# A change to a kernel

A Trainium2 kernel in raw Bass. Each change is traced through the code before it is run; then its result is given, and at the end why.

## The inputs

The reference program's inputs, by name, type and shape:

~~~text
x: float32 [4, 1024, 256]
ctx_768: float32 [4, 77, 192]
L0_xattn_Wq: float32 [256, 512]
L0_xattn_Wk: float32 [192, 512]
L0_xattn_Wv: float32 [192, 512]
L0_xattn_Wo: float32 [512, 256]
L0_xattn_bo: float32 [256]
L0_ffn_gate_w: float32 [256, 8]
L0_ffn_w1: float32 [8, 256, 1024]
L0_ffn_b1: float32 [8, 1024]
L0_ffn_w2: float32 [8, 1024, 256]
L0_ffn_b2: float32 [8, 256]
L1_xattn_Wq: float32 [256, 1024]
L1_xattn_Wk: float32 [192, 1024]
L1_xattn_Wv: float32 [192, 1024]
L1_xattn_Wo: float32 [1024, 256]
L1_xattn_bo: float32 [256]
L1_ffn_Wg: float32 [256, 16]
L1_ffn_bg: float32 [16]
L1_ffn_w1: float32 [16, 256, 256]
L1_ffn_b1: float32 [16, 1]
L1_ffn_w2: float32 [16, 256, 256]
L1_ffn_b2: float32 [16, 1]
L1_ffn_w3: float32 [16, 256, 256]
L1_ffn_b3: float32 [16, 1]
~~~

## The kernel

This version passes the check below. Parts that the changes do not touch are left out, as marked.

~~~python
from contextlib import ExitStack
import concourse.bass as bass
from concourse import mybir
F32 = mybir.dt.float32
F32R = mybir.dt.float32r
U32 = mybir.dt.uint32
ALU = mybir.AluOpType
ACT = mybir.ActivationFunctionType
AX_X = mybir.AxisListType.X
P = 128
B, S, D = 4, 1024, 256
KD = D // P
NT = S // P
NC, DC = 77, 192
CH = DC // 2
DH = 64
GH = 8
GP = GH // 2
GW = GH * NC
HALF = GW // 2
NCH = -(-GW // P)
PW = NCH * P
E0, F0, TOPK0 = 8, 1024, 2
FT = F0 // P
CHK = 512
NCK = S // CHK
TPC = CHK // P
# ... lines 28 to 30 left out
class Program:
    def __init__(self, nc, ctx):
        self.nc, self.ctx = nc, ctx
        self.bank = [ctx.enter_context(nc.psum_tensor(f"bank{i}", [P, 512], F32)) for i in range(8)]
        self.x = self.sb("x_res", [P, B * NT, D])
        self.mean = self.sb("mean", [P, B * NT])
        self.rstd = self.sb("rstd", [P, B * NT])
        self.ident = self.sb("ident", [P, P])
        self.route_w = self.sb("route_w", [P, B, TOPK0])
        self.route_i = self.sb("route_i", [P, B, 8], U32)
        self.ffn_bias = self.sb("ffn_bias", [P, B, D])
# ... lines 42 to 44 left out
    def wait_apart(self, engine, sem, value):
        engine.wait_ge(sem, value)
        spare = self.carry[:, self.carries:self.carries + 1]
        if engine is self.nc.vector:
            engine.memset(spare, 0.0)
        else:
            engine.tensor_tensor(spare, self.one[:], self.one[:], ALU.mult)
        self.carries += 1
    def sb(self, name, shape, dt=F32):
        return self.ctx.enter_context(self.nc.sbuf_tensor(name, shape, dt))
    def sem(self, name):
        return self.ctx.enter_context(self.nc.semaphore(name))
def load_phase(pr, x_in, ident_in):
    nc = pr.nc
    with ExitStack() as ctx:
        stats = ctx.enter_context(nc.sbuf_tensor("ld_stats", [P, B, NT, 6], F32))
        mv = ctx.enter_context(nc.sbuf_tensor("ld_mv", [P, B, NT, 2], F32))
        ve = ctx.enter_context(nc.sbuf_tensor("ld_ve", [P, B, NT], F32))
        power = ctx.enter_context(nc.sbuf_tensor("ld_power", [P, NT], F32))
        batch_in = [pr.sem(f"ld_batch_in{b}") for b in range(B)]
        ident_ready = pr.sem("ld_ident_in")
        stats_done = pr.sem("ld_stats_done")
        mv_done = pr.sem("ld_mv_done")
        ve_done = pr.sem("ld_ve_done")
        power_set = pr.sem("ld_power_set")
# ... lines 70 to 103 left out
def attention_phase(pr, name, heads, ctxT_in, wqT_in, wk_in, wv_in, wo_in, bo_in):
# ... lines 105 to 108 left out
    UB = 2 * NT
    PREPS = NT * (2 // groups)
    AHEAD = 2
    LAG_T, LAG_AV, LAG_RES, LAG_ST, LAG_AG, LAG_FIN = 2, 3, 4, 6, 8, 9
    STEPS = UB + LAG_FIN + 1
    n = name
    def place(it, k):
        shift, kk = divmod(k, UB)
# ... lines 117 to 122 left out
    with ExitStack() as ctx:
        def sb(nm, shape, dt=F32):
            return ctx.enter_context(nc.sbuf_tensor(f"{n}.{nm}", shape, dt))
        def sem(nm):
            return pr.sem(f"{n}_{nm}")
# ... lines 128 to 138 left out
        xT_hi = sb("xT_hi", [P, KD, S], F32R)
        xT_lo = sb("xT_lo", [P, KD, S], F32R)
        ER = 4
# ... lines 142 to 149 left out
        stats = sb("stats", [P, NT, 6])
        mv = sb("mv", [P, 2, NT, 2])
        ve = sb("ve", [P, 2, NT])
        power = sb("power", [P, NT])
# ... lines 154 to 158 left out
        zeroed, power_set = sem("zeroed"), sem("power_set")
        misc_written, misc_hi, misc_free = sem("misc_written"), sem("misc_hi"), sem("misc_free")
        vdiag_ready = sem("vdiag_ready")
        xn_ready, bo_added = sem("xn_ready"), sem("bo_added")
# ... lines 163 to 166 left out
        ve_done = sem("ve_done")
# ... lines 168 to 170 left out
        CPB = 4
# ... lines 172 to 192 left out
        def bodies_of(engine, body):
            body(0, first=True, last=bodies == 1)
            if bodies > 3:
                with engine.Fori(1, bodies - 1) as it:
                    body(it, first=False, last=False)
            elif bodies == 3:
                body(1, first=False, last=False)
            if bodies > 1:
                body(bodies - 1, first=False, last=True)
# ... lines 202 to 224 left out
        def _(pe):
            pe.wait_ge(proj_in, 48)
            for j in range(2 * pairs):
# ... lines 228 to 230 left out
                for c in range(2):
                    mm = pe.matmul(pr.bank[j % 4][:, 0:B * NC], w[:, c, :], cT[:, c, :], start=(c == 0), stop=(c == 1))
                mm.then_inc(proj_done, 1)
            pe.wait_ge(proj_copied, 2 * pairs)
            pe.wait_ge(weights_in, 48)
            def setup(it, q, j):
                b, p, g = pass_of(it, q)
                if j < 2 * KD:
                    odd, kd = divmod(j, KD)
                    lo = DH * odd
                    for pair in range(GP):
                        mm = pe.matmul(misc_bank[:, bass.ts(pair, NC)], wqT[lo:lo + DH, g * GP + pair, bass.ts(kd, P)],
                                       kb[lo:lo + DH, pair, :], start=True, stop=True)
                else:
                    c0, m = V_USES[j - 2 * KD]
                    for c in range(c0, c0 + m):
                        inside = [h for h in range(GP) if h * 2 * NC < (c + 1) * P and (h + 1) * 2 * NC > c * P]
                        for h in inside:
                            mm = pe.matmul(misc_bank[:, bass.ts(c - c0, D)], vdiag[:, h * PW + c * P:h * PW + c * P + P],
                                           wo[:, g * GP + h, :], start=(h == inside[0]), stop=(h == inside[-1]))
                return mm
            def prep(it, k):
                for kd in range(KD):
                    mm = pe.transpose(misc_bank[:, bass.ts(kd, P)], xn[:, k % 2, bass.ts(kd, P)], pr.ident[:])
                return mm
            def misc(it, at, use):
                if use[0] == "prep":
                    pe.wait_ge(xn_ready, prep_count(it, use[1]) + 1)
# ... lines 259 to 261 left out
                (prep(it, use[1]) if use[0] == "prep" else setup(it, use[1], use[2])).then_inc(misc_written, 1)
            def scores(it, k, ready):
# ... lines 264 to 267 left out
                for half in range(2):
                    i = 0
                    for kd in range(KD):
                        for xt, gm in ((xT_hi, g_hi), (xT_lo, g_hi), (xT_hi, g_lo)):
                            mm = pe.matmul(score_bank[k % 2][half][:, 0:HALF], xt[:, kd, bass.ts(t, P)],
                                           gm[:, p, kd, bass.ts(half, HALF)], start=(i == 0), stop=(i == 3 * KD - 1))
                            i += 1
                mm.then_inc(sc_done, 1)
            def probs_transpose(it, k):
# ... lines 277 to 279 left out
                for c in range(NCH):
                    bk = probT_bank[c // CPB]
                    mm = pe.transpose(bk[:, bass.ts(c % CPB, P)], ex[:, k % ER, bass.ts(c, P)], pr.ident[:])
                mm.then_inc(tr_done, 1)
            def attend(it, k):
# ... lines 285 to 289 left out
                for c in range(NCH):
                    for pt, vm in ((pT_hi, v_hi), (pT_lo, v_hi), (pT_hi, v_lo)):
                        mm = pe.matmul(av_bank[:, 0:D], pt[:, k % 2, bass.ts(c, P)], vm[:, p, c, :],
                                       start=(i == 0), stop=(i == 3 * NCH - 1))
                        i += 1
                mm.then_inc(av_done, 1)
            for at, use in enumerate(FIRST_USES):
                misc(0, at, use)
            def body(it, first, last):
                uses = numbered(it, last)
                done = len(FIRST_USES) + it * PER_BODY
                for k in range(STEPS if last else UB):
                    if k < UB:
                        for at, use in uses[k][:1]:
                            misc(it, at, use)
                        scores(it, k, done)
                        for at, use in uses[k][1:]:
                            misc(it, at, use)
                        done = done + len(uses[k])
                    if (k >= LAG_T or not first) and k < UB + LAG_T:
                        probs_transpose(it, k - LAG_T)
                    if (k >= LAG_AV or not first) and k < UB + LAG_AV:
                        attend(it, k - LAG_AV)
            bodies_of(pe, body)
        @block.scalar
        def _(act):
            for j in range(2 * pairs):
                act.wait_ge(proj_done, j + 1)
                dst = (kT if j < pairs else vT)[:, j % pairs, :]
                act.activation(dst, pr.bank[j % 4][:, 0:B * NC], ACT.Copy).then_inc(proj_copied, 1)
# ... lines 320 to 351 left out
            def body(it, first, last):
                uses = numbered(it, last)
                for k in range(UB + LAG_T if last else UB):
                    if k < UB:
                        for at, use in uses[k]:
                            misc(it, at, use)
                    if k >= LAG_T or not first:
                        probT_copy(it, k - LAG_T)
                    if k < UB:
                        exp(it, k)
            bodies_of(act, body)
        @block.vector
        def _(dve):
            dve.memset(vdiag[:], 0.0).then_inc(zeroed, 1)
            dve.memset(ex[:, :, GW:PW], 0.0).then_inc(zeroed, 1)
            dve.sem_inc(sub_done, 2)
            dve.sem_inc(tr_done, ER)
            dve.sem_inc(av_done, 2)
            dve.sem_inc(pT_copied, 1)
            dve.sem_inc(res_done, 1)
            dve.sem_inc(misc_free, 1)
# ... lines 373 to 381 left out
            def misc(it, at, use):
                if use[0] == "prep":
                    cols = bass.ts(use[1] % NT, P)
# ... lines 385 to 403 left out
            def normalise(it, k, at):
                b, _, t = place(it, k)
                dve.wait_ge(misc_written, at)
                dve.tensor_scalar(xn[:, k % 2, :], pr.x[:, b * NT + t, :], pr.mean[:, bass.ds(b * NT + t, 1)],
                                  pr.rstd[:, bass.ds(b * NT + t, 1)], ALU.subtract, ALU.mult).then_inc(xn_ready, 1)
# ... lines 409 to 426 left out
            def exp_sum(it, k):
                u = it * UB + k
                dve.wait_ge(exp_done, u + 1)
                dve.tensor_reduce(sm[:, k % 2, :], ex[:, k % ER, 0:GW].rearrange("p (h j) -> p h j", h=GH),
                                  AX_X, ALU.add).then_inc(sum_done, 1)
# ... lines 432 to 435 left out
            def residual(it, k):
                u = it * UB + k
                b, _, t = place(it, k)
                dve.wait_ge(av_done, u + 3)
                if prep_due(k):
                    dve.wait_ge(bo_added, prep_count(it, k) + 1)
                xt = pr.x[:, b * NT + t, :]
                dve.tensor_tensor(xt, xt, av_bank[:, 0:D], ALU.add).then_inc(res_done, 1)
            def finishes(k):
                return groups == 1 or k % UB >= NT
            def tile_stats(it, k):
                b, _, t = place(it, k)
                dve.bn_stats(stats[:, t, :], pr.x[:, b * NT + t, :])
# ... lines 449 to 451 left out
            def batch_mean(it, k):
                b, p, _ = place(it, k)
                dve.tensor_copy(pr.mean[:, bass.ts(b, NT)], mv[:, p, :, 0])
                dve.tensor_scalar(ve[:, p, :], mv[:, p, :, 1], EPS, None, ALU.add).then_inc(ve_done, 1)
# ... lines 456 to 462 left out
            def body(it, first, last):
                uses = numbered(it, last)
                done = len(FIRST_USES) + it * PER_BODY
                for k in range(STEPS if last else UB):
                    if (k >= LAG_ST or not first) and finishes(k - LAG_ST) and k < UB + LAG_ST:
                        if k >= UB + LAG_RES:
                            pr.wait_apart(dve, res_done, it * UB + k - LAG_ST + 2)
                        tile_stats(it, k - LAG_ST)
                    if (k >= LAG_AG or not first) and finishes(k - LAG_AG) and k < UB + LAG_AG:
                        if k >= UB + LAG_RES:
                            dve.drain()
                        tile_mean(it, k - LAG_AG)
                    if (k >= LAG_FIN or not first) and finishes(k - LAG_FIN) and (k - LAG_FIN) % NT == NT - 1:
                        if k >= UB + LAG_RES:
                            dve.drain()
                        batch_mean(it, k - LAG_FIN)
                    if prep_due(k + AHEAD + 1) and not (last and k + AHEAD + 1 >= UB):
                        normalise(it, k + AHEAD + 1, done)
                    if (k >= LAG_RES or not first) and k < UB + LAG_RES:
                        residual(it, k - LAG_RES)
                    if k < UB:
                        for at, use in uses[k][:1]:
                            misc(it, at, use)
                        score_max(it, k)
                    if (k >= 1 or not first) and k <= UB:
                        exp_sum(it, k - 1)
                    if k < UB:
                        for at, use in uses[k][1:]:
                            misc(it, at, use)
                    if (k >= 1 or not first) and k <= UB:
                        exp_rec(it, k - 1)
                    if k < UB:
                        score_sub(it, k)
                        done = done + len(uses[k])
                        if k % NT == NT - 1 and not last:
                            place_kv(it, k // NT + 2, done)
            bodies_of(dve, body)
        @block.gpsimd
        def _(pool):
            pool.memset(power[:], -0.5).then_inc(power_set, 1)
            pool.wait_ge(power_set, 1)
# ... lines 504 to 515 left out
            def add_bo(it, k):
                b, _, t = place(it, k)
                pr.wait_apart(pool, xn_ready, prep_count(it, k) + 1)
                xt = pr.x[:, b * NT + t, :]
                pool.tensor_tensor(xt, xt, bo[:], ALU.add).then_inc(bo_added, 1)
            def rstd(it, k):
                b, p, _ = place(it, k)
                count = it * (2 // groups) + (k // NT if groups == 1 else k // UB) + 1
                pr.wait_apart(pool, ve_done, count)
                pool.tensor_tensor(pr.rstd[:, bass.ts(b, NT)], ve[:, p, :], power[:], ALU.pow)
            for k in range(AHEAD):
                add_bo(0, k)
            def body(it, first, last):
                for k in range(STEPS if last else UB):
                    if (k >= 1 or not first) and k <= UB:
                        normalise_probs(it, k - 1)
                    if (k >= LAG_T or not first) and k < UB + LAG_T:
                        probT_lo(it, k - LAG_T)
                    if k < UB and prep_due(k + AHEAD) and not (last and k + AHEAD >= UB):
                        add_bo(it, k + AHEAD)
                    if (k >= LAG_FIN or not first) and (groups == 1 or (k - LAG_FIN) % UB >= NT) and (k - LAG_FIN) % NT == NT - 1:
                        rstd(it, k - LAG_FIN)
            bodies_of(pool, body)
def router_phase(pr, gate_in, b2_in, iota_in):
    nc = pr.nc
    with ExitStack() as ctx:
        def sb(nm, shape, dt=F32):
            return ctx.enter_context(nc.sbuf_tensor(f"rt.{nm}", shape, dt))
        def sem(nm):
            return pr.sem(f"rt_{nm}")
        XR = 4
# ... lines 547 to 566 left out
        xn_ready, summed = sem("xn_ready"), sem("summed")
# ... lines 568 to 580 left out
        def _(pe):
            pe.wait_ge(ones_set, 1)
            for b in range(B):
                for t in range(NT):
                    i = b * NT + t
                    pe.wait_ge(xn_ready, i + 1)
                    for kd in range(KD):
                        mm = pe.matmul(mean_bank[:, b * KD + kd:b * KD + kd + 1], xn[:, i % XR, bass.ts(kd, P)], ones[:],
                                       start=(i == 0 and kd == 0), stop=(t == NT - 1), skip_group_check=True)
                    mm.then_inc(summed, 1)
            pe.wait_ge(mean_copied, 1)
            pe.wait_ge(const_in, 48)
            for b in range(B):
                for kd in range(KD):
                    mm = pe.matmul(logit_bank[:, bass.ts(b, E0)], meanT[:, b, kd, :], gate[:, kd, :],
                                   start=(kd == 0), stop=(kd == KD - 1))
            mm.then_inc(logits_done, 1)
            pe.wait_ge(step, STEPS)
            for b in range(B):
                mm = pe.transpose(comb_bank[0:E0, bass.ts(b, P)], comb[:, b, :], pr.ident[:])
            mm.then_inc(combT_done, 1)
            pe.wait_ge(combT_copied, 1)
            for b in range(B):
                mm = pe.matmul(bias_bank[b // 2][:, bass.ts(b % 2, D)], combT[:, b, :], b2[:], start=True, stop=True)
            mm.then_inc(bias_done, 1)
        @block.vector
        def _(dve):
            dve.memset(ones[:], 1.0).then_inc(ones_set, 1)
            for i in range(B * NT):
                if i >= XR:
                    dve.wait_ge(summed, i - XR + 1)
                dve.tensor_scalar(xn[:, i % XR, :], pr.x[:, i, :], pr.mean[:, i:i + 1], pr.rstd[:, i:i + 1],
                                  ALU.subtract, ALU.mult).then_inc(xn_ready, 1)
# ... lines 614 to 626 left out
            then(dve.tensor_reduce(neg[:], lg, AX_X, ALU.max))
            then(dve.tensor_tensor(ez[:], lg, each(neg[:]), ALU.subtract))
            dve.wait_ge(exp_done, 1)
            then(dve.tensor_reduce(tot[:], ez[:], AX_X, ALU.add))
            then(dve.reciprocal(rtot[:], tot[:]))
            then(dve.tensor_tensor(probs[:], ez[:], each(rtot[:]), ALU.mult))
            for b in range(B):
                then(dve.max(top[:, b, :], probs[:, b, :]))
                then(dve.max_index(pr.route_i[:, b, :], top[:, b, :], probs[:, b, :]))
            then(dve.tensor_copy(topi[:], pr.route_i[:]))
            then(dve.tensor_tensor(pair[:], top[:, :, 0], top[:, :, 1], ALU.add))
            then(dve.reciprocal(rpair[:], pair[:]))
            dve.tensor_tensor(pr.route_w[:], top[:, :, 0:TOPK0], rpair[:].unsqueeze(2).to_broadcast([P, B, TOPK0]),
                              ALU.mult).then_inc(bias_done, 2)
            dve.wait_ge(bias_done, 2)
            for b in range(B):
                dve.tensor_scalar(hit[:, b, 0, :], iota[:], topi[:, b, 0:1], pr.route_w[:, b, 0:1], ALU.is_equal, ALU.mult)
                then(dve.tensor_scalar(hit[:, b, 1, :], iota[:], topi[:, b, 1:2], pr.route_w[:, b, 1:2],
                                       ALU.is_equal, ALU.mult))
                then(dve.tensor_tensor(comb[:, b, :], hit[:, b, 0, :], hit[:, b, 1, :], ALU.add))
            assert count[0] == STEPS, count
            dve.wait_ge(combT_done, 1)
            dve.tensor_copy(combT[:].rearrange("e b p -> e (b p)"), comb_bank[0:E0, 0:B * P]).then_inc(combT_copied, 1)
            dve.wait_ge(bias_done, 3)
            for h in range(2):
                dve.tensor_copy(pr.ffn_bias[:, 2 * h:2 * h + 2, :].rearrange("p b d -> p (b d)"), bias_bank[h][:])
        @block.scalar
        def _(act):
            act.wait_ge(step, 2)
            act.activation(ez[:], ez[:], ACT.Exp).then_inc(exp_done, 1)
        @block.gpsimd
        def _(pool):
            pass
# ... lines 660 to 670 stand in the diff
        def sem(nm):
            return pr.sem(f"f0_{nm}")
        raw = sb("raw", [P, WC])
        w_hi = sb("w_hi", [P, JOBS, WC], F32R)
        w_lo = sb("w_lo", [P, JOBS, WC], F32R)
        b1 = sb("b1", [P, JOBS, FT])
        xT_hi = sb("xT_hi", [P, KD, S], F32R)
# ... lines 678 to 695 stand in the diff
        block = ctx.enter_context(nc.Block())
        def w1_of(w, j, kd, f):
# ... lines 698 to 717 stand in the diff
                pe.wait_ge(xn_ready, b * NT + t + 1)
                pe.wait_ge(xT_lo_done, b * NT + t + 1)
                for kd in range(KD):
# ... lines 721 to 732 stand in the diff
                        mm = pe.matmul(h_bank[i % 2][:], w1_of(wt, j, kd, f), xt[:, kd, bass.ts(c, CHK)],
                                       start=(n == 0), stop=(n == 3 * KD - 1))
# ... lines 735 to 867 stand in the diff
    ER = 32
    WC = 3 * KD * D
    GT = Q * P
    with ExitStack() as outer:
        def osb(nm, shape, dt=F32):
            return outer.enter_context(nc.sbuf_tensor(f"f1.{nm}", shape, dt))
        rows = osb("rows", [P, Q, E1], U32)
        gatew = osb("gatew", [P, Q, E1])
        with ExitStack() as ctx:
            def sb(nm, shape, dt=F32):
                return ctx.enter_context(nc.sbuf_tensor(f"f1c.{nm}", shape, dt))
            def sem(nm):
                return pr.sem(f"f1c_{nm}")
            XR = 8
            xn = sb("xn", [P, XR, D])
            xT = sb("xT", [P, 2, KD, CHK])
            wg = sb("wg", [P, KD, ER])
            bg = sb("bg", [P, 1])
            lg = sb("lg", [P, S])
            ex = sb("ex", [P, S])
            vals = sb("vals", [P, K1])
            idx = sb("idx", [P, K1], U32)
            first_row = sb("first_row", [P, 1])
            nmax = sb("nmax", [P, 1])
            tot = sb("tot", [P, 1])
            rtot = sb("rtot", [P, 1])
            idxf = sb("idxf", [P, 2, K1])
            ev = sb("ev", [P, K1])
            pv = sb("pv", [P, 2, K1])
            const_in, row_set = sem("const_in"), sem("row_set")
            xn_ready, xn_sent = sem("xn_ready"), [sem(f"xn_sent{i}") for i in range(XR)]
            tr_done, xT_copied, logits_done = sem("tr_done"), sem("xT_copied"), sem("logits_done")
# ... lines 900 to 903 left out
            t_bank = [pr.bank[2], pr.bank[3]]
            i_bank, v_bank = pr.bank[4], pr.bank[5]
            NCH8 = B * NCK
            block = ctx.enter_context(nc.Block())
            @block.sync
            def _(sp):
# ... lines 910 to 914 left out
                for i in range(B * NT):
                    sp.wait_ge(xn_ready, i + 1)
# ... lines 917 to 921 left out
            def _(pe):
                pe.wait_ge(const_in, 32)
                for i in range(B * NT):
                    pe.wait_ge(xn_ready, i + 1)
                    if i >= 2:
                        pe.wait_ge(xT_copied, i - 1)
                    for kd in range(KD):
                        mm = pe.transpose(t_bank[i % 2][:, bass.ts(kd, P)], xn[:, i % XR, bass.ts(kd, P)], pr.ident[:])
                    mm.then_inc(tr_done, 1)
                    if i % TPC == TPC - 1:
                        c = i // TPC
                        b, half = c // NCK, c % NCK
                        pe.wait_ge(xT_copied, i + 1)
                        for kd in range(KD):
                            mm = pe.matmul(lg_bank[half][ER * b:ER * b + ER, :], wg[:, kd, :], xT[:, c % 2, kd, :],
                                           start=(kd == 0), stop=(kd == KD - 1))
                        mm.then_inc(logits_done, 1)
# ... lines 939 to 943 left out
            def _(act):
                for i in range(B * NT):
                    act.wait_ge(tr_done, i + 1)
                    c, t = divmod(i, TPC)
                    if t == 0 and c >= 2:
                        act.wait_ge(logits_done, c - 1)
                    act.activation(xT[:, c % 2, :, bass.ts(t, P)],
                                   t_bank[i % 2][:, 0:D].rearrange("p (k t) -> p k t", k=KD), ACT.Copy).then_inc(xT_copied, 1)
# ... lines 952 to 956 left out
            def _(dve):
                for b in range(B):
                    dve.memset(first_row[ER * b:ER * b + ER, :], float(b * S)).then_inc(row_set, 1)
                for i in range(B * NT):
# ... lines 961 to 963 left out
                    dve.tensor_scalar(xn[:, i % XR, :], pr.x[:, i, :], pr.mean[:, i:i + 1], pr.rstd[:, i:i + 1],
                                      ALU.subtract, ALU.mult).then_inc(xn_ready, 1)
# ... lines 966 to 971 left out
                for half in range(2):
                    ins = dve.tensor_scalar(lg[:, bass.ts(half, CHK)], lg_bank[half][:], bg[:, 0:1], None, ALU.add)
                then(ins)
                for r in range(K1 // 8):
                    cols = bass.ts(r, 8)
                    then(dve.max(vals[:, cols], lg[:]))
                    if r == 0:
                        dve.tensor_scalar(nmax[:], vals[:, 0:1], -1.0, None, ALU.mult).then_inc(nmax_done, 1)
                    dve.max_index(idx[:, cols], vals[:, cols], lg[:])
                    if r == 0:
                        dve.wait_ge(exp_done, 1)
                    if r < K1 // 8 - 1:
                        then(dve.match_replace(lg[:], vals[:, cols], lg[:], LOWEST))
                then(dve.tensor_copy(ex[:, 0:1], tot[:]))
                dve.wait_ge(row_set, B)
                for a in range(2):
                    ins = dve.tensor_scalar(idxf[:, a, :], idx[:], first_row[:, 0:1], None, ALU.add)
                ins.then_inc(idx_ready, 1)
                dve.sem_inc(ev_done, 1)
# ... lines 991 to 1003 left out
        with ExitStack() as ctx:
            def sb(nm, shape, dt=F32):
                return ctx.enter_context(nc.sbuf_tensor(f"f1.{nm}", shape, dt))
            def sem(nm):
                return pr.sem(f"f1_{nm}")
            raw = sb("raw", [P, 2, WC])
            w_hi = sb("w_hi", [P, 2, WC], F32R)
            w_lo = sb("w_lo", [P, 2, WC], F32R)
# ... lines 1012 to 1022 left out
            raw_in = [sem("raw_in0"), sem("raw_in1")]
# ... lines 1024 to 1028 left out
            h_done, relu_done, h_hi, h_lo = sem("h_done"), sem("relu_done"), sem("h_hi"), sem("h_lo")
            y_done, y_out_ready = sem("y_done"), sem("y_out_ready")
            added = [sem(f"added{q}") for q in range(Q)]
            t_bank = [pr.bank[0], pr.bank[1]]
            h_bank = [pr.bank[2], pr.bank[3]]
            y_bank = [pr.bank[4], pr.bank[5]]
            block = ctx.enter_context(nc.Block())
            PAIRS = E1 // 2
            def w_of(w, s, layer, kd, cols):
                base = (layer * KD + kd) * D
                return w[:, s, base + cols.start:base + cols.stop]
            @block.sync
            def _(sp):
                for n, bi in enumerate((b1_in, b2_in, b3_in)):
                    sp.dma_start(bias[:, n, :], bi.to_broadcast([P, E1])).then_inc(bias_in, 16)
                with sp.Fori(0, PAIRS) as it:
                    for s in range(2):
                        sp.wait_ge(w_lo_done, it * 2 + s + 1)
                        for n, w in enumerate((w1_in, w2_in, w3_in)):
                            sp.dma_start(raw[:, s, bass.ts(n, KD * D)].rearrange("p (c o) -> p c o", c=KD),
                                         w[bass.ds(it * 2 + s, 1)].rearrange("e (c p) o -> p (e c) o", p=P)).then_inc(raw_in[s], 16)
                for s in range(2):
                    sp.wait_ge(raw_in[s], 48 * PAIRS)
                sp.wait_ge(bias_in, 48)
            @block.gpsimd
            def _(pool):
                def fetch(it, s):
                    e = it * 2 + s
                    pr.wait_apart(pool, in_T, e + 1)
                    pool.tensor_copy(cur_in[:, s, :], rows[:, :, bass.ds(e, 1)].rearrange("p q o -> p (q o)")).then_inc(cur_set, 1)
# ... lines 1059 to 1062 left out
                def add_out(it, s):
                    e = it * 2 + s
                    pool.tensor_copy(cur_out[:, s, :], rows[:, :, bass.ds(e, 1)].rearrange("p q o -> p (q o)")).then_inc(cur_out_set, 1)
                    pr.wait_apart(pool, cur_out_set, e + 1)
                    pr.wait_apart(pool, y_out_ready, e + 3)
                    for q in range(Q):
                        pool.indirect_dma_start(y_out.rearrange("b s d -> (b s) d"),
                                                bass.IndirectOffsetOnAxis(ap=cur_out[:, s, q:q + 1], axis=0),
                                                yo[:, s, q, :], None, compute_op=ALU.add).then_inc(added[q], 16)
                    for q in range(Q):
                        pr.wait_apart(pool, added[q], e * 16 + 16)
                    pool.sem_inc(yo_free, 1)
                pool.sem_inc(in_T, 2)
                pool.sem_inc(yo_free, 2)
# ... lines 1077 to 1086 left out
            def _(pe):
                def turn(it, s):
# ... lines 1089 to 1092 left out
                    for kd in range(KD):
                        for q in range(Q):
                            mm = pe.transpose(t_bank[s][:, kd * GT + q * P:kd * GT + q * P + P],
                                              xg[:, s, q, bass.ts(kd, P)], pr.ident[:])
                    mm.then_inc(in_T, 1)
                def layer(it, s, n):
# ... lines 1099 to 1102 left out
                    else:
                        pe.wait_ge(h_lo, it * 4 + (n - 1) * 2 + s + 1)
                    for m in range(KD):
                        i = 0
                        for kd in range(KD):
                            for wt, at in ((w_hi, a_hi), (w_hi, a_lo), (w_lo, a_hi)):
                                mm = pe.matmul(h_bank[s][:, bass.ts(m, GT)],
# ... lines 1110 to 1112 left out
                    mm.then_inc(h_done, 1)
                def last(it, s):
                    e = it * 2 + s
                    pe.wait_ge(h_lo, it * 4 + 2 + s + 1)
                    pe.wait_ge(y_out_ready, e + 1)
                    for q in range(Q):
                        i = 0
                        for kd in range(KD):
                            for wt, at in ((w_hi, a_hi), (w_hi, a_lo), (w_lo, a_hi)):
                                mm = pe.matmul(y_bank[s][:, bass.ts(q, D)], at[:, s, kd, bass.ts(q, P)],
                                               w_of(wt, s, 2, kd, slice(0, D)), start=(i == 0), stop=(i == 3 * KD - 1))
                                i += 1
                    mm.then_inc(y_done, 1)
# ... lines 1126 to 1134 left out
            def _(act):
                def split_weights(it, s):
                    act.wait_ge(raw_in[s], it * 48 + 48)
                    act.wait_ge(y_done, it * 2 + s + 1)
                    act.activation(w_hi[:, s, :], raw[:, s, :], ACT.Copy).then_inc(w_hi_done, 1)
                def input_hi(it, s):
                    act.wait_ge(in_T, it * 2 + s + 3)
                    act.activation(a_hi[:, s, :, :].rearrange("p c t -> p (c t)"), t_bank[s][:], ACT.Copy).then_inc(in_hi, 1)
                def relu(it, s, n):
# ... lines 1144 to 1148 left out
                    act.activation(a_hi[:, s, :, :].rearrange("p c t -> p (c t)"), act_f[:, s, :], ACT.Copy).then_inc(h_hi, 1)
# ... lines 1150 to 1161 left out
            def _(dve):
                dve.sem_inc(w_lo_done, 2)
                dve.sem_inc(in_lo, 2)
                dve.sem_inc(y_done, 2)
                dve.sem_inc(y_out_ready, 2)
                dve.wait_ge(bias_in, 48)
                with dve.Fori(0, PAIRS) as it:
                    pr.wait_apart(dve, y_out_ready, it * 2 + 2)
                    dve.tensor_copy(bias_now[:, :, 0:3], bias[:, :, bass.ds(it * 2, 2)].rearrange("p n s -> p s n")).then_inc(bias_set, 1)
# ... lines 1171 to 1180 left out
                    for n in range(2):
                        for s in range(2):
                            dve.wait_ge(h_hi, it * 4 + n * 2 + s + 1)
                            dve.tensor_tensor(a_lo[:, s, :, :].rearrange("p c t -> p (c t)"), act_f[:, s, :],
                                              a_hi[:, s, :, :].bitcast(F32).rearrange("p c t -> p (c t)"),
                                              ALU.subtract).then_inc(h_lo, 1)
# ... lines 1187 to 1193 left out
def build(nc, x_in, ident_in, iota_in, ctxT_in, a0, gate_in, f0, a1, f1, xn_dram, y_out, upto=9):
    with ExitStack() as ctx:
        pr = Program(nc, ctx)
# ... lines 1197 to 1263 left out
~~~

## The check

Each version is built for the chip and then run in the instruction-level simulator with its race detector on. The run must end, and the outputs must be finite and agree with the reference within bounds. A version can fail by a data race, a semaphore race, a deadlock, NaN or inf, wrong values, a read of memory that it has not written, or a refusal by the build. The simulator fills memory that was never written with NaN and refuses most reads of bytes that still belong to an earlier tile.

## Change 1, to the kernel above

~~~diff
--- before.py
+++ after.py
@@ -660,11 +660,18 @@
 def ffn0_phase(pr, w1_in, b1_in, w2_in):
     nc = pr.nc
     JOBS = TOPK0
-    SP_PIECES = 8
+    PIECES = 8
     W1C = KD * F0
     WC = W1C + FT * D
-    PIECE = WC // SP_PIECES
-    HT = JOBS * NCK * FT
+    PIECE = WC // PIECES
+    JH = NCK * FT
+    HT = JOBS * JH
+    LAG, RING = 2, 4
+    LAG_RES = LAG + 1
+    SPLIT_AT = LAG + 1
+    NEXT_LN = HT - FT
+    STATS_AT = LAG_RES + 1
+    AGGR_AT = STATS_AT + NT
     with ExitStack() as ctx:
         def sb(nm, shape, dt=F32):
             return ctx.enter_context(nc.sbuf_tensor(f"f0.{nm}", shape, dt))
@@ -678,18 +685,21 @@
         xT_lo = sb("xT_lo", [P, KD, S], F32R)
         xn = sb("xn", [P, 2, D])
         hid = sb("hid", [P, 2, CHK])
-        h_hi = sb("h_hi", [P, 2, CHK], F32R)
-        h_lo = sb("h_lo", [P, 2, CHK], F32R)
+        h_hi = sb("h_hi", [P, RING, CHK], F32R)
+        h_lo = sb("h_lo", [P, RING, CHK], F32R)
         stats = sb("stats", [P, NT, 6])
         mv = sb("mv", [P, NT, 2])
         ve = sb("ve", [P, NT])
         power = sb("power", [P, NT])
-        raw_in, raw_hi, raw_free, b1_in_done = sem("raw_in"), sem("raw_hi"), sem("raw_free"), sem("b1_in")
+        w1_in_done, w2_in_done = sem("w1_in"), sem("w2_in")
+        b1_in_done = [sem(f"b1_in{j}") for j in range(JOBS)]
+        raw_hi, raw_free = sem("raw_hi"), sem("raw_free")
         xn_ready, bias_added = sem("xn_ready"), sem("bias_added")
         xT_written, xT_hi_done, xT_lo_done = sem("xT_written"), sem("xT_hi_done"), sem("xT_lo_done")
         h_done, gelu_done, h_hi_done, h_lo_done = sem("h_done"), sem("gelu_done"), sem("h_hi_done"), sem("h_lo_done")
         y_step, y_read = sem("y_step"), sem("y_read")
-        stats_done, mv_done, ve_done, rstd_done = sem("stats_done"), sem("mv_done"), sem("ve_done"), sem("rstd_done")
+        stats_done, mv_done, ve_done, power_set = sem("stats_done"), sem("mv_done"), sem("ve_done"), sem("power_set")
+        GELU_CR, Y_CR, READ_CR = JH + 2, RING, 2 * TPC
         h_bank = [pr.bank[0], pr.bank[1]]
         y_bank = pr.bank[2:6]
         t_bank = [pr.bank[6], pr.bank[7]]
@@ -698,20 +708,44 @@
             return w[:, j, kd * F0 + f * P:kd * F0 + f * P + P]
         def w2_of(w, j, f):
             return w[:, j, W1C + f * D:W1C + f * D + D]
+        def y_of(i, t):
+            return y_bank[2 * (i // FT % 2) + t // 2][:, bass.ts(t % 2, D)]
+        def parts(i):
+            i = i % HT
+            return i // JH, i // FT % NCK, i % FT
+        def bodies_of(engine, body):
+            body(0, first=True, last=False)
+            with engine.Fori(1, B - 1) as b:
+                body(b, first=False, last=False)
+            body(B - 1, first=False, last=True)
+        def preps_of_step(i, last):
+            if i < TPC:
+                return [TPC + i]
+            if i >= NEXT_LN and i < NEXT_LN + TPC and not last:
+                return [NT + i - NEXT_LN]
+            return []
+        def split_of_step(i, last):
+            j, q = i // JH, i % JH - SPLIT_AT
+            if 0 <= q < PIECES and not (last and j == JOBS - 1):
+                return [(j + 1) * PIECES + q]
+            return []
         @block.sync
         def _(sp):
             with sp.Fori(0, B) as b:
                 for j in range(JOBS):
                     e = sp.value_load(pr.route_i[0:1, b, j:j + 1], min_val=0, max_val=E0 - 1)
-                    sp.wait_ge(raw_free, b * (JOBS * SP_PIECES) + j * SP_PIECES + 1)
+                    sp.wait_ge(raw_free, b * (JOBS * PIECES) + j * PIECES + 1)
                     sp.dma_start(raw[:, 0:W1C].rearrange("p (c f) -> p c f", c=KD),
-                                 w1_in[bass.ds(e, 1)].rearrange("o (c p) f -> p (o c) f", p=P)).then_inc(raw_in, 16)
+                                 w1_in[bass.ds(e, 1)].rearrange("o (c p) f -> p (o c) f", p=P)).then_inc(w1_in_done, 16)
                     sp.dma_start(raw[:, W1C:WC].rearrange("p (c d) -> p c d", c=FT),
-                                 w2_in[bass.ds(e, 1)].rearrange("o (c p) d -> p (o c) d", p=P)).then_inc(raw_in, 16)
-                    sp.wait_ge(gelu_done, b * HT + 2)
-                    sp.dma_start(b1[:, j, :], b1_in[bass.ds(e, 1)].rearrange("o p f -> p (o f)")).then_inc(b1_in_done, 16)
-            sp.wait_ge(raw_in, 32 * JOBS * B)
-            sp.wait_ge(b1_in_done, 16 * JOBS * B)
+                                 w2_in[bass.ds(e, 1)].rearrange("o (c p) d -> p (o c) d", p=P)).then_inc(w2_in_done, 16)
+                    sp.wait_ge(gelu_done, b * HT + j * JH + GELU_CR - JH)
+                    sp.dma_start(b1[:, j, :],
+                                 b1_in[bass.ds(e, 1)].rearrange("o p f -> p (o f)")).then_inc(b1_in_done[j], 16)
+            sp.wait_ge(w1_in_done, 16 * JOBS * B)
+            sp.wait_ge(w2_in_done, 16 * JOBS * B)
+            for j in range(JOBS):
+                sp.wait_ge(b1_in_done[j], 16 * B)
         @block.tensor
         def _(pe):
             def prep(b, t):
@@ -721,12 +755,12 @@
                     mm = pe.transpose(t_bank[t % 2][:, bass.ts(kd, P)], xn[:, t % 2, bass.ts(kd, P)], pr.ident[:])
                 mm.then_inc(xT_written, 1)
             def hidden(b, i):
-                j, c, f = i // (NCK * FT), i // FT % NCK, i % FT
-                if i % (NCK * FT) == 0:
-                    pe.wait_ge(raw_free, b * (JOBS * SP_PIECES) + (j + 1) * SP_PIECES + 1)
+                j, c, f = parts(i)
+                if i % JH == 0:
+                    pe.wait_ge(raw_free, b * (JOBS * PIECES) + j * PIECES + PIECES // 2 + 1)
                 if j == 0 and f == 0:
                     pe.wait_ge(xT_lo_done, b * NT + (c + 1) * TPC + 2)
-                pe.wait_ge(gelu_done, b * HT + i + 1)
+                pe.wait_ge(gelu_done, b * HT + i - 1 + GELU_CR)
                 n = 0
                 for kd in range(KD):
                     for wt, xt in ((w_hi, xT_hi), (w_hi, xT_lo), (w_lo, xT_hi)):
@@ -735,133 +769,174 @@
                         n += 1
                 mm.then_inc(h_done, 1)
             def output(b, i):
-                j, c, f = i // (NCK * FT), i // FT % NCK, i % FT
+                j, c, f = parts(i)
+                if i % JH == 0:
+                    pe.wait_ge(raw_free, b * (JOBS * PIECES) + (i // JH + 1) * PIECES + 1)
                 pe.wait_ge(h_lo_done, b * HT + i + 3)
+                if f == 0:
+                    pe.wait_ge(y_read, b * (HT // FT * TPC) + (i // FT - 1) * TPC + READ_CR)
                 for t in range(TPC):
-                    if f == 0:
-                        pe.wait_ge(y_read, b * (HT // FT * TPC) + (i // FT) * TPC + t - TPC + 1 + TPC)
                     n = 0
                     for ht, wt in ((h_hi, w_hi), (h_lo, w_hi), (h_hi, w_lo)):
-                        mm = pe.matmul(y_bank[t][:, 0:D], ht[:, i % 2, bass.ts(t, P)], w2_of(wt, j, f),
-                                       start=(f == 0 and n == 0), stop=(f == FT - 1 and n == 2))
+                        mm = pe.matmul(y_of(i, t), ht[:, i % RING, bass.ts(t, P)], w2_of(wt, j, f),
+                                       start=(f == 0 and n == 0), stop=(f == FT - 1 and n == 2), skip_group_check=True)
                         n += 1
                 mm.then_inc(y_step, 1)
-            with pe.Fori(0, B) as b:
-                for t in range(NT):
-                    prep(b, t)
-                for i in range(HT + 1):
+            for t in range(TPC):
+                prep(0, t)
+            def body(b, first, last):
+                for i in range(HT + LAG if last else HT):
                     if i < HT:
                         hidden(b, i)
-                    if i >= 1:
-                        output(b, i - 1)
+                        for t in preps_of_step(i, last):
+                            prep(b, t)
+                    if i >= LAG or not first:
+                        output(b, i - LAG)
+            bodies_of(pe, body)
         @block.scalar
         def _(act):
             def split_hi(b, piece):
-                j, q = divmod(piece, SP_PIECES)
+                g, q = divmod(piece, PIECES)
                 if q == 0:
-                    act.wait_ge(raw_in, b * (32 * JOBS) + 32 * (j + 1))
-                    act.wait_ge(y_step, b * HT + 2)
-                act.activation(w_hi[:, j, bass.ts(q, PIECE)], raw[:, bass.ts(q, PIECE)], ACT.Copy).then_inc(raw_hi, 1)
+                    act.wait_ge(w1_in_done, b * (16 * JOBS) + 16 * (g + 1))
+                    if g:
+                        act.wait_ge(y_step, b * HT + (g - 1) * JH + Y_CR)
+                if q == PIECES // 2:
+                    act.wait_ge(w2_in_done, b * (16 * JOBS) + 16 * (g + 1))
+                act.activation(w_hi[:, g % JOBS, bass.ts(q, PIECE)], raw[:, bass.ts(q, PIECE)],
+                               ACT.Copy).then_inc(raw_hi, 1)
             def prep(b, t):
                 act.wait_ge(xT_written, b * NT + t + 1)
-                act.activation(xT_hi[:, :, bass.ts(t, P)], t_bank[t % 2][:, 0:D].rearrange("p (c t) -> p c t", c=KD),
+                act.activation(xT_hi[:, :, bass.ts(t % NT, P)],
+                               t_bank[t % 2][:, 0:D].rearrange("p (c t) -> p c t", c=KD),
                                ACT.Copy).then_inc(xT_hi_done, 1)
             def gelu(b, i):
-                j, f = i // (NCK * FT), i % FT
+                j, f = i // JH, i % FT
+                if i % JH == 0:
+                    act.wait_ge(b1_in_done[j], b * 16 + 16)
                 act.wait_ge(h_done, b * HT + i + 1)
                 act.wait_ge(h_lo_done, b * HT + i + 1)
-                if i == 0:
-                    act.wait_ge(b1_in_done, b * (16 * JOBS) + 16 * JOBS)
                 act.activation(hid[:, i % 2, :], h_bank[i % 2][:], ACT.Gelu, bias=b1[:, j, f:f + 1]).then_inc(gelu_done, 1)
-            with act.Fori(0, B) as b:
-                for t in range(NT):
-                    prep(b, t)
-                for q in range(SP_PIECES):
-                    split_hi(b, q)
+            for t in range(TPC):
+                prep(0, t)
+            for piece in range(PIECES):
+                split_hi(0, piece)
+            def body(b, first, last):
                 for i in range(HT):
                     gelu(b, i)
-                    if i < SP_PIECES:
-                        split_hi(b, SP_PIECES + i)
+                    for t in preps_of_step(i, last):
+                        prep(b, t)
+                    for piece in split_of_step(i, last):
+                        split_hi(b, piece)
+            bodies_of(act, body)
         @block.vector
         def _(dve):
             dve.sem_inc(raw_free, 1)
             dve.sem_inc(xT_lo_done, 2)
-            dve.sem_inc(gelu_done, 2)
+            dve.sem_inc(gelu_done, GELU_CR)
             dve.sem_inc(h_lo_done, 2)
-            dve.sem_inc(y_read, TPC)
-            dve.sem_inc(y_step, 2)
+            dve.sem_inc(y_read, READ_CR)
+            dve.sem_inc(y_step, Y_CR)
             def normalise(b, t):
-                dve.wait_ge(xT_written, b * NT + t - 1) if t >= 2 else None
+                if t >= 2:
+                    dve.wait_ge(xT_written, b * NT + t - 1)
                 col = bass.ds(b * NT + t, 1)
                 dve.tensor_scalar(xn[:, t % 2, :], pr.x[:, b * NT + t, :], pr.mean[:, col], pr.rstd[:, col],
                                   ALU.subtract, ALU.mult).then_inc(xn_ready, 1)
             def prep_lo(b, t):
                 dve.wait_ge(xT_hi_done, b * NT + t + 1)
-                cols = bass.ts(t, P)
+                cols = bass.ts(t % NT, P)
                 dve.tensor_tensor(xT_lo[:, :, cols], t_bank[t % 2][:, 0:D].rearrange("p (c t) -> p c t", c=KD),
                                   xT_hi[:, :, cols].bitcast(F32), ALU.subtract).then_inc(xT_lo_done, 1)
             def split_lo(b, piece):
-                j, q = divmod(piece, SP_PIECES)
-                dve.wait_ge(raw_hi, b * (JOBS * SP_PIECES) + piece + 1)
+                g, q = divmod(piece, PIECES)
+                dve.wait_ge(raw_hi, b * (JOBS * PIECES) + piece + 1)
                 cols = bass.ts(q, PIECE)
-                dve.tensor_tensor(w_lo[:, j, cols], raw[:, cols], w_hi[:, j, cols].bitcast(F32),
+                dve.tensor_tensor(w_lo[:, g % JOBS, cols], raw[:, cols], w_hi[:, g % JOBS, cols].bitcast(F32),
                                   ALU.subtract).then_inc(raw_free, 1)
             def split_hidden(b, i):
-                dve.wait_ge(gelu_done, b * HT + i + 3)
-                dve.wait_ge(y_step, b * HT + i + 1)
-                dve.tensor_copy(h_hi[:, i % 2, :], hid[:, i % 2, :]).then_inc(h_hi_done, 1)
+                dve.wait_ge(gelu_done, b * HT + i + 1 + GELU_CR)
+                dve.wait_ge(y_step, b * HT + i - RING + 1 + Y_CR)
+                dve.tensor_copy(h_hi[:, i % RING, :], hid[:, i % 2, :]).then_inc(h_hi_done, 1)
                 dve.wait_ge(h_hi_done, b * HT + i + 1)
-                dve.tensor_tensor(h_lo[:, i % 2, :], hid[:, i % 2, :], h_hi[:, i % 2, :].bitcast(F32),
+                dve.tensor_tensor(h_lo[:, i % RING, :], hid[:, i % 2, :], h_hi[:, i % RING, :].bitcast(F32),
                                   ALU.subtract).then_inc(h_lo_done, 1)
             def residual(b, i):
-                j, c = i // (NCK * FT), i // FT % NCK
-                dve.wait_ge(y_step, b * HT + i + 3)
+                j, c, _ = parts(i)
+                shift = i // HT
+                dve.wait_ge(y_step, b * HT + i + 1 + Y_CR)
                 for t in range(TPC):
-                    xt = pr.x[:, b * NT + c * TPC + t, :]
+                    tile = c * TPC + t + shift * NT
+                    xt = pr.x[:, b * NT + tile, :]
                     if j == 0:
-                        dve.wait_ge(bias_added, b * NT + c * TPC + t + 1)
+                        dve.wait_ge(bias_added, b * NT + tile + 1)
                     elif t == 0:
-                        dve.wait_ge(y_read, b * (JOBS * NCK * TPC) + TPC * (NCK + c + 1))
-                    dve.scalar_tensor_tensor(out=xt, in0=y_bank[t][:, 0:D], scalar=pr.route_w[:, b, j:j + 1], in1=xt,
+                        dve.wait_ge(y_read, b * (HT // FT * TPC) + (i // FT + 1 - NCK) * TPC + READ_CR)
+                    dve.scalar_tensor_tensor(out=xt, in0=y_of(i, t), scalar=pr.route_w[:, b + shift, j:j + 1], in1=xt,
                                              op0=ALU.mult, op1=ALU.add).then_inc(y_read, 1)
+            def tile_stats(b, t):
+                if t == 0:
+                    pr.wait_apart(dve, y_read, (b + 1) * (HT // FT * TPC) + READ_CR)
+                dve.bn_stats(stats[:, t, :], pr.x[:, b * NT + t, :]).then_inc(stats_done, 1)
             def batch_stats(b):
-                pr.wait_apart(dve, rstd_done, b + 1)
-                pr.wait_apart(dve, y_read, (b + 1) * (JOBS * NCK * TPC) + TPC)
-                for t in range(NT):
-                    dve.bn_stats(stats[:, t, :], pr.x[:, b * NT + t, :]).then_inc(stats_done, 1)
                 pr.wait_apart(dve, stats_done, b * NT + NT)
                 for t in range(NT):
                     dve.bn_aggr(mv[:, t, :], stats[:, t, :]).then_inc(mv_done, 1)
                 pr.wait_apart(dve, mv_done, b * NT + NT)
                 dve.tensor_copy(pr.mean[:, bass.ts(b, NT)], mv[:, :, 0])
                 dve.tensor_scalar(ve[:], mv[:, :, 1], EPS, None, ALU.add).then_inc(ve_done, 1)
-            with dve.Fori(0, B) as b:
-                for t in range(NT):
-                    normalise(b, t)
-                    if t >= 1:
-                        prep_lo(b, t - 1)
-                prep_lo(b, NT - 1)
-                for q in range(SP_PIECES):
-                    split_lo(b, q)
-                for i in range(HT + 1):
+            normalise(0, 0)
+            for t in range(TPC):
+                normalise(0, t + 1)
+                prep_lo(0, t)
+            for piece in range(PIECES):
+                split_lo(0, piece)
+            def body(b, first, last):
+                for i in range(HT + LAG_RES + 1 if last else HT):
                     if i < HT:
                         split_hidden(b, i)
-                        if i < SP_PIECES:
-                            split_lo(b, SP_PIECES + i)
-                    if i >= 1 and i % FT == 0:
-                        residual(b, i - 1)
-                batch_stats(b)
+                        for t in preps_of_step(i, last):
+                            if t + 1 < (NT if last else NT + TPC + 1):
+                                normalise(b, t + 1)
+                            prep_lo(b, t)
+                        for piece in split_of_step(i, last):
+                            split_lo(b, piece)
+                    if (i >= LAG_RES or not first) and (i - LAG_RES) % FT == FT - 1:
+                        residual(b, i - LAG_RES)
+                    if not first and STATS_AT <= i < AGGR_AT:
+                        tile_stats(b - 1, i - STATS_AT)
+                    if not first and i == AGGR_AT:
+                        batch_stats(b - 1)
+                if last:
+                    for t in range(NT):
+                        tile_stats(b, t)
+                    batch_stats(b)
+            bodies_of(dve, body)
         @block.gpsimd
         def _(pool):
-            pool.memset(power[:], -0.5).then_inc(rstd_done, 1)
-            pool.wait_ge(rstd_done, 1)
-            with pool.Fori(0, B) as b:
-                for t in range(NT):
-                    pr.wait_apart(pool, xn_ready, b * NT + t + 1)
-                    xt = pr.x[:, b * NT + t, :]
-                    pool.tensor_tensor(xt, xt, pr.ffn_bias[:, b, :], ALU.add).then_inc(bias_added, 1)
+            def add_bias(b, t):
+                shift = t // NT
+                pr.wait_apart(pool, xn_ready, b * NT + t + 1)
+                xt = pr.x[:, b * NT + t, :]
+                pool.tensor_tensor(xt, xt, pr.ffn_bias[:, b + shift, :], ALU.add).then_inc(bias_added, 1)
+            def rstd(b):
                 pr.wait_apart(pool, ve_done, b + 1)
-                pool.tensor_tensor(pr.rstd[:, bass.ts(b, NT)], ve[:], power[:], ALU.pow).then_inc(rstd_done, 1)
+                pool.tensor_tensor(pr.rstd[:, bass.ts(b, NT)], ve[:], power[:], ALU.pow)
+            pool.memset(power[:], -0.5).then_inc(power_set, 1)
+            pool.wait_ge(power_set, 1)
+            for t in range(TPC):
+                add_bias(0, t)
+            def body(b, first, last):
+                for t in range(TPC, NT):
+                    add_bias(b, t)
+                if not first:
+                    rstd(b - 1)
+                if not last:
+                    for t in range(NT, NT + TPC):
+                        add_bias(b, t)
+                else:
+                    rstd(b)
+            bodies_of(pool, body)
 def expert_choice_phase(pr, y_out, xn_dram, wg_in, bg_in, w1_in, b1_in, w2_in, b2_in, w3_in, b3_in):
     nc = pr.nc
     Q = B // 2
~~~

### Trace

1. Hunks, in order.
- Constants: `PIECE`=512, `JH`=16, `HT`=32, `LAG`=2, `RING`=4, `LAG_RES`=3, `SPLIT_AT`=3, `NEXT_LN`=24, `STATS_AT`=4, `AGGR_AT`=12.
- `h_hi`, `h_lo` get 4 slots; `raw_in` splits into `w1_in_done`, `w2_in_done`; one `b1_in_done` per job; `rstd_done` is replaced by `power_set`; credits 18, 4, 8.
- `y_of` puts two tiles in each of banks 2 to 5; step tables; new SP waits.
- PE: new waits, `output` lags 2, `skip_group_check=True`.
- ACT, DVE, Pool: preps, splits, residuals, statistics and `rstd` cross batch borders; the `rstd_done` wait and increment go.

Below, G = 2b+j is the job, n = 32b+i the step, T = 8b+t the tile.

2. Space. The rings grow by 8 KiB per partition. `x` 32, `raw` 16, `w_hi`+`w_lo` 64, `xT` 16, rings 16, `hid` 4, `xn` 2 and `ffn_bias` 4 make about 154 KiB, far from the limit.

3. Weights. `W1C`=2048, so pieces 0 to 3 are w1 and 4 to 7 are w2. SP waits `raw_free` ≥ 8G+1 (1, 9, …, 57): all eight `split_lo` of job G−1. Only one DMA per semaphore is then in flight, and ACT waits 16(G+1). Is slot `g % JOBS` overwritten early? `split_hi` waits `y_step` ≥ 32b+16(g−1)+4, which is 16(G−1) real outputs, the whole of job G−2; its hidden matmuls come earlier, and the Trainium skill ("PSUM — Partial Sum Buffer") states that matmuls complete in program order. That last output is issued at step 1 of job G−1, the split at step 3: no cycle. `hidden` waits 8G+5 (four pieces), `output` 8G+9 (eight). The last body skips g=2, giving 64 pieces for 8 jobs.

4. `b1`. SP waits `gelu_done` ≥ 16G+2; less the credit of 18 that is 16(G−1) gelus, job G−2, the last reader of `b1[:, j, :]`. For G=0 and 1 the values 2 and 18 are met by the credit, and no gelu precedes the credit because `hidden(0,0)` waits for 17. ACT waits `b1_in_done[j]` ≥ 16b+16 at i=0 and 16.

5. Hidden ring. `hidden` waits n+17, so gelu n−2 has freed `h_bank`. `gelu` waits `h_lo_done` ≥ n+1, which is n−1 real, freeing `hid`. `split_hidden` waits `gelu_done` ≥ n+19 (gelu n) and `y_step` ≥ n+1 (n−3 real outputs, so output n−4, the same ring slot). `output` waits n+3, `h_lo` of n. For `output(b, -2)`: `parts` gives (1,1,6), slot 2, bank pair 1, equal to i=30. Consistent.

6. Preps. `normalise` runs T=0 to 4 in the prologue, t=5 to 8 at steps 0 to 3, t=9 to 12 at steps 24 to 27, and stops at t=7 in the last body: contiguous, 32 in all. Each from T=2 on waits `xT_written` ≥ T−1 for its `xn` slot. `xT` columns 512 to 1023 are rewritten at steps 0 to 3, after the previous batch's i=24 to 31; columns 0 to 511 at steps 24 to 27, after i=16 to 23. The transposes follow those matmuls on PE and ACT waits `xT_written`. `hidden` waits `xT_lo_done` ≥ 8b+6 and 8b+10 before first use.

7. y banks between engines. Chunk m = n//8 uses pair m%2. `output` at f=0 waits `y_read` ≥ 4(m−1)+8, so chunk m−2 is read. `residual` runs at i=10, 18, 26 and at i=2 of the next body (34 in the last), waiting for output n. With i=−1: shift −1, tile t−4, `route_w[:, b-1]`, wait 16b−8 real reads, chunk 4b−3, the same tiles. DVE and PE stay on different pairs.

8. Groups inside one bank. For chunk 0, t=0 writes bank 2 columns 0 to 255 and t=1 columns 256 to 511, each with `start=(f == 0 and n == 0)`. Does the second start disturb the first group? The PSUM page named in step 3 states that such a matmul clears the written-bits of the whole 2 KiB bank on the quadrants it writes, and that the other group's next matmul then overwrites. Order at f=0: t=0 three matmuls, then t=1 starts and clears t=0's bits. At f=1, n=0, t=0 overwrites. Tiles t=0 and t=2 lose their f=0 term, one eighth of the hidden contraction, in every chunk. `skip_group_check=True` is set, and the router's use starts only once per bank. The result is finite and wrong, visible at the output comparison.

9. Statistics. `tile_stats(b-1, 0)` at step 4 waits 16b+8, all residuals of batch b−1, the last issued at step 2. `stats` is rewritten after the `mv_done` wait of the previous batch. Pool's `add_bias` for tiles 0 to 3 falls in the previous body, for 4 to 7 ahead of `rstd`, so the `bias_added` waits at steps 10 and 18 do not hang on `ve_done` of step 12.

10. The removed `pr.wait_apart(dve, rstd_done, b + 1)`. It kept DVE's `dve.tensor_scalar(ve[:], ...)` behind Pool's read of the single `ve[:]`. What orders them now?
- Batches 0→1 and 1→2: in body b Pool runs `rstd(b - 1)`, then `add_bias(b, 8..11)`. DVE in body b+1 waits `bias_added` ≥ 8b+9 to 8b+12 at step 10 and writes `ve` at step 12. The Trainium skill ("GPSIMD Engine Reference") states that each core takes the next instruction after finishing its share of the last and that completion needs all eight cores, so the read is over.
- Batches 2→3: the last Pool body is `add_bias(3, 4..7)`, `rstd(2)`, `rstd(3)`. The final `bias_added` increment, 32, comes before `rstd(2)`, and `rstd` has no `then_inc`. DVE writes `ve` at step 12 (`ve_done`=3), and again in `batch_stats(3)` after waits on `y_read`, `stats_done`, `mv_done`, all raised by DVE itself. No semaphore raised by Pool after `rstd(2)` exists. Pool's read of `ve` and DVE's next write are unordered: a write-after-read race in SBUF, present in the dependency graph on every schedule even though Pool would normally be early.

11. Forecast. Steps 2 to 7 and 9 show no hang and no refusal. Two faults remain: the lost partial sums of step 8 and the unordered `ve` access of step 10. The first arises earlier but raises nothing until outputs are compared after the run; the second is met by the race detector during the last body of `ffn0_phase`. The data race should be reported first, with wrong values as the outcome should the detector let it through.

Verdict before the run: it fails with a data race (chance of passing: 2 in 100).

### Result

The version failed with a data race.

~~~text
RaceCondition: Single-core race (core 0)
WRITE(f0.ve) without proper synchronization with prior op READ(f0.ve) which is Pool instruction #219, but this WRITE is only synchronized with Pool instructions through #217.
Prior Instruction I-7600 :  PL TensorTensor out=[dt.float32@rstd_set+16:[[32, 128], [1, 8]]] in=[dt.float32@f0.ve_set:[[8, 128], [1, 8]], dt.float32@f0.power_set:[[8, 128], [1, 8]]] op=AluOpType.pow 
Current Instruction I-7421 : DVE TensorScalarPtr out=[dt.float32@f0.ve_set:[[8, 128], [1, 8]]] in=[dt.float32@f0.mv_set+1:[[16, 128], [2, 8]], 0.00001] op0=AluOpType.add reverse0=False op1=AluOpType.bypass reverse1=False apply_transpose=False is_tensor_scalar_addr=False is_scalar_tensor_tensor=False is_tensor_tensor_scan=False negate_second_output=False  update:S[f0_ve_done]++1
~~~

## Trying a fix

Step 10 found the race: Pool #219 is the `pow` of `rstd(2)`, while the DVE write to `f0.ve` is ordered only through Pool #217. The `ve` write needs a wait on that read's completion. Step 8's two starts per bank also need mending, as they would corrupt values.

~~~diff
--- before.py
+++ after.py
@@ -780,5 +780,5 @@
                     for ht, wt in ((h_hi, w_hi), (h_lo, w_hi), (h_hi, w_lo)):
                         mm = pe.matmul(y_of(i, t), ht[:, i % RING, bass.ts(t, P)], w2_of(wt, j, f),
-                                       start=(f == 0 and n == 0), stop=(f == FT - 1 and n == 2), skip_group_check=True)
+                                       start=(f == 0 and n == 0 and t % 2 == 0), stop=(f == FT - 1 and n == 2), skip_group_check=True)
                         n += 1
                 mm.then_inc(y_step, 1)
@@ -885,4 +885,5 @@
                 pr.wait_apart(dve, mv_done, b * NT + NT)
                 dve.tensor_copy(pr.mean[:, bass.ts(b, NT)], mv[:, :, 0])
+                dve.wait_ge(power_set, b + 1)
                 dve.tensor_scalar(ve[:], mv[:, :, 1], EPS, None, ALU.add).then_inc(ve_done, 1)
             normalise(0, 0)
@@ -922,5 +923,5 @@
             def rstd(b):
                 pr.wait_apart(pool, ve_done, b + 1)
-                pool.tensor_tensor(pr.rstd[:, bass.ts(b, NT)], ve[:], power[:], ALU.pow)
+                pool.tensor_tensor(pr.rstd[:, bass.ts(b, NT)], ve[:], power[:], ALU.pow).then_inc(power_set, 1)
             pool.memset(power[:], -0.5).then_inc(power_set, 1)
             pool.wait_ge(power_set, 1)
~~~

The memset and `rstd(0)` to `rstd(b-1)` raise `power_set` to b+1, so each `ve` write follows the previous read. `rstd(b)` still waits for `ve_done` from that write, so its increment is ordered after the wait, and no cycle forms. The even tile's start clears the bank once; the odd tile's first matmul then overwrites its own columns. The remaining risk is a fault hidden behind this race, such as one in left-out lines. Chance of passing: 87 in 100.

The patched version passed the check.

The run confirms that the race on `f0.ve` is gone and that the values agree; it was not run on a chip. The patch cures the fault: `batch_stats(3)` now waits for the read in `rstd(2)`, and the wait holds back only the `ve` write and what follows it on DVE. The `start` hunk was not tested alone. A two-slot `ve`, as in attention, would be another place to mend.

## Why change 1 failed

The message's rule is that a write must be synchronised with an earlier read on another engine. The Trainium skill ("Trainium Architecture — The Big Picture") calls such unsynchronised access a real hazard. Before the change, `.then_inc(rstd_done, 1)` and `pr.wait_apart(dve, rstd_done, b + 1)` protected the single `ve[:]`.

A late Pool on a chip would give batch 2 the `rstd` of batch 3, though the margin is over twenty steps (not run).

The trace in hindsight. Step 10 decided it: it followed the removed `rstd_done` wait batch by batch and found the last body uncovered.

The message settles the ranking of step 11: the detector stops the run before any output comparison. It names batch 2, which agrees with step 10's view that `bias_added` covers the two earlier borders in the checker.

The wrong values of step 8 were not run by themselves. They rest on the PSUM page, and the patched version, which starts each bank once in each chunk, gives values that agree. Its pass shows that the new `start` condition is sound, not that the old one fails.

To carry over. When a loop is re-pipelined into first, middle and last bodies and a wait guarding a single-slot buffer shared by two engines is removed, find for each body the increment that follows the read and the wait that precedes the next write. The last body may drop the work whose semaphore gave that order in the others.
